# A change to a kernel

A Trainium2 kernel in raw Bass. Each change is traced through the code before it is run; then its result is given, and at the end why.

## The inputs

From the reference program:

~~~python
kernel_name = 'mk_vit_tower_d1_tok_img512_r4_83a207'
~~~

The reference program's inputs, by name, type and shape:

~~~text
x: float32 [64, 3, 112, 112]
L0_tok_W_patch: float32 [768, 128]
L0_tok_b_patch: float32 [128]
L0_tok_pos_embed: float32 [1, 49, 128]
L0_tok_W_coord: float32 [128, 8]
L0_tok_b_coord: float32 [8]
L0_tok_W_spinor: float32 [128, 4]
L0_tok_b_spinor: float32 [4]
L0_tok_W_embed: float32 [8, 128]
L0_tok_b_embed: float32 [128]
L0_tok_ln_gamma: float32 [128]
L0_tok_ln_beta: float32 [128]
L0_tok_W_out: float32 [128, 128]
L0_tok_b_out: float32 [128]
L0_attn_Lambda_re: float32 [128, 64]
L0_attn_Lambda_im: float32 [128, 64]
L0_attn_P: float32 [128, 64, 2]
L0_attn_B: float32 [128, 64, 2]
L0_attn_C: float32 [128, 64, 2]
L0_attn_D: float32 [128]
L0_attn_log_step: float32 [128]
L0_ffn_gate_w: float32 [8, 128]
L0_ffn_gate_b: float32 [8]
L0_ffn_sw1: float32 [2, 512, 128]
L0_ffn_sb1: float32 [2, 512]
L0_ffn_sw2: float32 [2, 128, 512]
L0_ffn_sb2: float32 [2, 128]
L0_ffn_rw1: float32 [8, 512, 128]
L0_ffn_rb1: float32 [8, 512]
L0_ffn_rw2: float32 [8, 128, 512]
L0_ffn_rb2: float32 [8, 128]
~~~

## The kernel

This version passes the check below. Parts that the changes do not touch are left out, as marked.

~~~python
from contextlib import ExitStack
import concourse.bass as bass
from concourse import mybir
F32 = mybir.dt.float32
F32R = mybir.dt.float32r
F16 = mybir.dt.float16
BF16 = mybir.dt.bfloat16
I32 = mybir.dt.int32
U32 = mybir.dt.uint32
ALU = mybir.AluOpType
ACT = mybir.ActivationFunctionType
AX = mybir.AxisListType
B, C, IMG, P = 64, 3, 112, 16
NH = IMG // P
L = NH * NH
D = 128
DC, DS = 8, 4
N = 64
F = 512
FO = F // 128
NS, E = 2, 8
NX = NS + E
T = B * L
PAIR = 2 * L
NPAIR = B // 2
GP = 4
GT = GP * PAIR
NG = T // GT
# ... lines 29 to 35 left out
CONV_H = 16
CONVS = D // CONV_H
HB = 4
HALF = HB // 2
W_OUT = 3
W_CONV = 12
W_END = 17
LN_EPS = 1e-5
KIND = 8
BLK = 256
NB = (2 * T + E * (BLK - 1)) // BLK
SLOTS = NB * BLK
TILES_OF = BLK // 128
NQ = SLOTS // 128
NSH = NG * NS
RA = FO + F
RB = FO * D + D
NJ = NPAIR * 2
# ... lines 54 to 59 stand in the diff
ORDER = list(range(LEAD))
for _i in range(NB):
    ORDER.append(NSH + _i)
    if _i % EVERY == EVERY - 1 and LEAD + _i // EVERY < NSH:
        ORDER.append(LEAD + _i // EVERY)
# ... lines 65 to 70 stand in the diff
NV = V_B1 + NX * FO
def tower(nc, x, W_patch, b_patch, pos_embed, W_coord, b_coord, W_spinor, b_spinor, W_embed, b_embed,
          ln_gamma, ln_beta, W_out, b_out, Lambda_re, Lambda_im, P_, B_, C_, D_, log_step,
          gate_w, gate_b, sw1, sb1, sw2, sb2, rw1, rb1, rw2, rb2, c_ident, c_tan, c_dft, out):
    ctx = ExitStack()
    with ctx:
        base = (nc.sbuf_base + 31) // 32 * 32
        end = {}
        def place(name, shape, region, dt=F32):
            size = 2 if dt in (F16, BF16) else 4
            for n in shape[1:]:
                size *= n
            at = end[region]
            end[region] = (at + size + 31) // 32 * 32
            return nc.alloc_sbuf_tensor_at(name, shape, dt, offset=at)
# ... lines 86 to 88 left out
        def sem(name):
            return ctx.enter_context(nc.semaphore(name))
        at = base
# ... lines 92 to 114 left out
        lim = place("lim", [HP, 128], "su")
        praw = place("praw", [HP, 128, 2], "su")
        braw = place("braw", [HP, 128, 2], "su")
        craw = place("craw", [HP, 128, 2], "su")
        lsraw = place("lsraw", [HP, 2], "su")
        lsrep = place("lsrep", [HP, 2, N], "su")
        kk = place("kk", [L, D, KIND], "a")
        kf = place("kf", [128, CH // 4 * L], "a")
        zeros = place("zeros", [L, D], "su")
        Wp = place("Wp", [128, KT, D], "a")
        wout = place("wout", [D, D], "a")
        wce = place("wce", [D, D], "a")
        assert end["a"] <= base + SA, (end["a"] - base, SA)
        ws1 = place("ws1", [D, NS, 2, F], "w", F32R)
# ... lines 129 to 136 stand in the diff
        region("rk", end["y"], 0)
        yh = place("yh", [D, T], "y", F32R)
        yl = place("yl", [D, T], "y", F32R)
        rk_end = end["y"]
        y32 = [place(f"y32{i}", [D, GT], "y") for i in range(2)]
        acc = place("acc", [D, GT], "y")
        lg, pr, eq, rank = (place(n, [PAIR, NPAIR, E], "y") for n in ("lg", "pr", "eq", "rank"))
        hot = [place(f"hot{i}", [PAIR, NPAIR, E], "y") for i in range(2)]
        red = place("red", [PAIR, NPAIR], "y")
        cwk = [place(f"cwk{i}", [PAIR, NPAIR], "y") for i in range(2)]
        sel = place("sel", [PAIR, E, NPAIR], "y", BF16)
        low = place("low", [PAIR, PAIR], "y", BF16)
        allone = place("allone", [PAIR, PAIR], "y", BF16)
        upto = place("upto", [PAIR, E * NPAIR], "y")
# ... lines 151 to 157 left out
        posi = place("posi", [PAIR, NJ], "y", I32)
        posq = place("posq", [PAIR, NJ], "y", I32)
        qh = place("qh", [PAIR, NJ], "y", F16)
        rh = place("rh", [PAIR, NJ], "y", F16)
        colf = place("colf", [PAIR, 128], "y")
        pidf = place("pidf", [128, 1], "y")
        step256 = place("step256", [PAIR, NCNT], "y")
        nothing = place("nothing", [PAIR, E * NPAIR], "y")
        idf = place("idf", [PAIR, NPAIR], "y")
        idh = place("idh", [PAIR, NPAIR], "y", F16)
        dump = place("dump", [128, NQ], "y")
        inv = place("inv", [128, 2, NQ], "y")
        who = place("who", [128, NQ], "y")
        flag = place("flag", [128, NQ], "y")
        take = place("take", [128, NQ], "y", U32)
        srcf = place("srcf", [128, NQ], "y")
        give = place("give", [128, NQ], "y", U32)
# ... lines 175 to 179 left out
        xg = [place(f"xg{i}", [128, TILES_OF, D], "x") for i in range(AHEAD)]
        x32 = [place(f"x32{i}", [D, BLK], "x") for i in range(2)]
        og = [place(f"og{i}", [128, TILES_OF, D], "x") for i in range(2)]
        rowof = place("rowof", [PAIR, 128, JG], "x", F16)
# ... lines 184 to 198 left out
        raw1 = place("raw1", [128, NX * FO, D], "st")
        raw2 = place("raw2", [D, NX, F], "st")
        cv = [place(f"cv{i}", [128, 4 * PAIR], "cv") for i in range(2)]
        gf = [place(f"gf{i}", [128, FO, GT], "g") for i in range(2)]
        Bm = [place(f"Bm{i}", [PAIR, 128, JG], "g", F16) for i in range(2)]
        Am = [place(f"Am{i}", [PAIR, NQ, JG], "g", F16) for i in range(2)]
        Av = [place(f"Av{i}", [PAIR, NQ, JG], "g", F16) for i in range(2)]
        ym = [place(f"ym{i}", [PAIR, GP, D], "g") for i in range(4)]
        first = place("first", [PAIR, E, NPAIR], "g")
        more = place("more", [PAIR, E, NCNT], "g")
# ... lines 209 to 239 left out
        none = place("none", [PAIR, 2 * GP], "k")
        ones = place("ones", [1, PAIR], "k", F32R)
        bhi = place("bhi", [1, 2, D], "k", F32R)
        blo = place("blo", [1, 2, D], "k", F32R)
        ksb = place("ksb", [L, D], "k")
        rev = place("rev", [PAIR, E], "k")
        assert end["k"] <= nc.sbuf_usable_end, (end["k"], nc.sbuf_usable_end)
        kpad = nc.dram_tensor("kpad", [HB, 2 * L, D // HB], F32).ap()
        yd = nc.dram_tensor("yd", [T, D], F32).ap()
        rd = nc.dram_tensor("rd", [2 * T + SLOTS, D], F32).ap()
        bank = [ctx.enter_context(nc.psum_tensor(f"bank{i}", [128, 512], F32)) for i in range(8)]
        ld_par, ld_tok, ld_vec, ld_wp = sem("ld_par"), sem("ld_tok"), sem("ld_vec"), sem("ld_wp")
        ld_x = [sem(f"ld_x{c}") for c in range(C)]
# ... lines 253 to 260 stand in the diff
        st_zero, st_k, st_out = sem("st_zero"), sem("st_k"), [sem(f"st_out{i}") for i in range(2)]
        st_y = [sem(f"st_y{i}") for i in range(4)]
        lsrep_ready, par_T, ls_T, vec_T = sem("lsrep_ready"), sem("par_T"), sem("ls_T"), sem("vec_T")
        wcT_ready, wce_T, tok_const, s2_ready = sem("wcT_ready"), sem("wce_T"), sem("tok_const"), sem("s2_ready")
        zero_ready, coef_ready, pool_const = sem("zero_ready"), sem("coef_ready"), sem("pool_const")
        bias_ready = sem("bias_ready")
        b_ready, sq_ready, rec_ready, q_ready = (sem(n) for n in ("b_ready", "sq_ready", "rec_ready", "q_ready"))
        cauchy_done, kf_ready, kf_T, kk_ready, at_ready, k_T, k_ready = (sem(n) for n in (
            "cauchy_done", "kf_ready", "kf_T", "kk_ready", "at_ready", "k_T", "k_ready"))
        tp_done = [sem(f"tp_done{i}") for i in range(2)]
        tp_copied = [sem(f"tp_copied{i}") for i in range(2)]
        x_sorted = [sem(f"x_sorted{c}") for c in range(C)]
        proj_done, xT_ready, a_done, mani_read, xtok_ready, xtok_used, xn_ready = (
            [sem(f"{n}{i}") for i in range(2)] for n in
            ("proj_done", "xT_ready", "a_done", "mani_read", "xtok_ready", "xtok_used", "xn_ready"))
        xnT_done, xnT_ready, wout_done, h_ready, u_ready = (
            [sem(f"{n}{i}") for i in range(2)] for n in
            ("xnT_done", "xnT_ready", "wout_done", "h_ready", "u_ready"))
        stats_ready, rstd_ready = ([sem(f"{n}{i}") for i in range(2)] for n in ("stats_ready", "rstd_ready"))
        w_T, w_hi, w_lo, biases_in = sem("w_T"), sem("w_hi"), sem("w_lo"), sem("biases_in")
        conv_done, conv_copied, conv_T, conv_read = sem("conv_done"), sem("conv_copied"), sem("conv_T"), sem("conv_read")
        stats2, rstd2, y_T, yh_ready, yl_ready = (sem(n) for n in ("stats2", "rstd2", "y_T", "yh_ready", "yl_ready"))
        y_ready = [sem(f"y_ready{i}") for i in range(2)]
        gate_done, lg_ready, exp_ready, sel_ready, rank_T = (sem(n) for n in (
            "gate_done", "lg_ready", "exp_ready", "sel_ready", "rank_T"))
        sort_const, sort_tables, own_ready, hot_ready, inv_T, idx_ready = (sem(n) for n in (
            "sort_const", "sort_tables", "own_ready", "hot_ready", "inv_T", "idx_ready"))
        up_done, act_done, split_done, down_done = sem("up_done"), sem("act_done"), sem("split_done"), sem("down_done")
        acc_ready, sum_T, h_added = sem("acc_ready"), sem("sum_T"), sem("h_added")
        tin_done, x_ready, og_ready = (sem(n) for n in ("tin_done", "x_ready", "og_ready"))
        scl_ready, out_ready = sem("scl_ready"), sem("out_ready")
        block = ctx.enter_context(nc.Block())
        def weights(i):
            if i < NS:
                return ws1[:, i, 0, :]
            if i < NX:
                return sta[:, i - NS, FO:FO + F]
            if i < NX + NS:
                return ws2[:, i - NX, :]
            return stb[:, i - NX - NS, 0:FO * D]
        def shared_at(q):
            return 0 <= q < NU and ORDER[q] < NSH
        def routed_at(q):
            return 0 <= q < NU and ORDER[q] >= NSH
        def width(q):
            return GT if ORDER[q] < NSH else BLK
        def bias1(n, o):
# ... lines 308 to 314 stand in the diff
            return v.unsqueeze(0)
        def over_l(v, k):
            return v[:, bass.ds(CH * k, CH)].unsqueeze(2).broadcast_to([128, CH, L])
        def cauchy_b(engine, ops, k):
            ops.tensor_tensor(bT[:, :, :], over_l(s2, k), tan2[:, :].unsqueeze(1).broadcast_to([128, CH, L]), ALU.mult)
            engine.drain()
            ops.tensor_tensor(bT[:, :, :], bT[:, :, :], over_l(par[:, 7, :], k), ALU.subtract).then_inc(b_ready, 1)
        def conv_weights(i):
            return W_CONV + i * (W_END - W_CONV) // CONVS
        def conv_channel(i):
            return (i * CONV_H + D // 2) % D
        def pairs(k, half):
            return bass.ds(2 * GP * k + GP * half, GP)
        @block.sync
        def _(sp_):
            def load_x(k, c):
                src = x[bass.ds(TI * k, TI), c].rearrange("b (p i) w -> b p (i w)", p=NH)
                sp_.dma_start(Xc[c][:, :], src).then_inc(ld_x[c], 16)
            def load(dst, src, s):
                sp_.dma_start(dst, src).then_inc(s, 16)
# ... lines 335 to 339 left out
            load(tan2[:, :], c_tan[0:1, :].broadcast_to([128, L]), ld_tok)
# ... lines 341 to 344 left out
            load(bsp[:, :], rows(b_spinor).broadcast_to([PAIR, DS]), ld_tok)
            load(tcol[:, :], c_tan[1, :].unsqueeze(1), ld_tok)
            load(dft[:, :], c_dft, ld_tok)
            load(gbb[:, :], rows(gate_b).broadcast_to([PAIR, E]), ld_tok)
            sp_.wait_ge(zero_ready, 1)
            sp_.dma_start(kpad[:, L:2 * L, :].rearrange("b l d -> l b d"),
                          zeros[:, :].rearrange("l (b d) -> l b d", b=HB)).then_inc(st_zero, 16)
            sp_.dma_start(skip[L - 1:L, :], D_.unsqueeze(0)).then_inc(ld_skip, 16)
            with sp_.Fori(1, TILES) as k:
                for c in range(C):
                    sp_.wait_ge(x_sorted[c], k)
                    load_x(k, c)
            sp_.wait_ge(bias_ready, 1)
            sp_.wait_ge(st_zero, 16)
            for dst, src in ((raw1[:, 0:NS * FO, :], sw1), (raw1[:, NS * FO:NX * FO, :], rw1)):
                sp_.dma_start(dst, src.rearrange("e (o p) d -> p (e o) d", p=128)).then_inc(ld_raw, 16)
            for dst, src in ((raw2[:, 0:NS, :], sw2), (raw2[:, NS:NX, :], rw2)):
                sp_.dma_start(dst, src.rearrange("e d f -> d e f")).then_inc(ld_raw, 16)
            sp_.wait_ge(st_zero, 16)
            def zero_block(b, lo, hi, s):
                src = kpad[lo:hi, L:2 * L, :].rearrange("b l h -> b (l h)").unsqueeze(0).broadcast_to([L, hi - lo, L * D // HB])
                dst = Tt[b * L:(b + 1) * L, lo:hi, b * L:(b + 1) * L, :].rearrange("m b l h -> m b (l h)")
                sp_.dma_start(dst, src).then_inc(s, 16)
            def toeplitz(block):
                for b in range(2):
                    src = bass.AP(kpad.tensor, block * 2 * L * (D // HB), [[D // HB, L], [1, L * D // HB]])
                    dst = Tt[b * L:(b + 1) * L, block, (1 - b) * L:(2 - b) * L, :].rearrange("m l h -> m (l h)")
                    sp_.dma_start(dst, src).then_inc(ld_toep[block], 16)
            zero_block(0, HALF, HB, ld_zero)
            sp_.wait_ge(cauchy_done, TILES)
            zero_block(1, 0, HB, ld_zero)
            sp_.wait_ge(k_ready, 1)
            sp_.dma_start(kpad[:, 0:L, :].rearrange("b l d -> l b d"), ksb[:, :].rearrange("l (b d) -> l b d", b=HB)).then_inc(st_k, 16)
            sp_.wait_ge(st_k, 16)
            for block in range(HALF, HB):
                toeplitz(block)
            zero_block(0, 0, HALF, ld_zero0)
            for block in range(HALF):
                toeplitz(block)
            for half in range(2):
                sp_.wait_ge(proj_done[half], TILES)
            sp_.dma_start(rbb[:, :, :], rb2.unsqueeze(0).broadcast_to([128, E, D])).then_inc(ld_rbb, 16)
            def store_y(c):
                sp_.wait_ge(y_ready[c % 2], c // 2 + 1)
                dst_ = yd[GT * c:GT * (c + 1), :].rearrange("(p i) d -> i p d", p=GP)
# ... lines 390 to 401 stand in the diff
                        sp_.wait_ge(scattered[i], 16 * TILES_OF * (NB // 2))
                if c >= RKS:
                    sp_.wait_ge(out_ready, c - RKS + 1)
                for k in range(2):
                    part = rd[T * k + GT * c:T * k + GT * (c + 1), :].rearrange("(p i) d -> i p d", p=GP)
                    sp_.dma_start(rk[c % RKS][:, k, :, :], part).then_inc(ld_r[c % RKS], 16)
            def store(c):
                sp_.wait_ge(out_ready, c + 1)
                dst_ = out.rearrange("b l d -> (b l) d")[GT * c:GT * (c + 1), :].rearrange("(p i) d -> i p d", p=GP)
                sp_.dma_start(dst_, osb[c % 2][:, :, :]).then_inc(st_out[c % 2], 16)
            for c in range(NG):
                store_y(c)
            sp_.wait_ge(own_ready, 1)
            sp_.wait_ge(w_hi, 2 * NX)
            sp_.wait_ge(biases_in, 1)
# ... lines 417 to 420 left out
            for c in range(NG):
                store(c)
                if c + RKS < NG:
                    load_routed(c + RKS)
            for i in range(2):
                sp_.wait_ge(st_out[i], 16 * NG // 2)
        @block.gpsimd
        def _(pool):
# ... lines 429 to 431 left out
            for at, src in ((V_BPATCH, rows(b_patch)), (V_GAMMA, rows(ln_gamma)), (V_BETA, rows(ln_beta)), (V_RB2, rb2),
                            (V_SB2, sb2), (V_B1, sb1.rearrange("e (o p) -> (e o) p", p=128)),
                            (V_B1 + NS * FO, rb1.rearrange("e (o p) -> (e o) p", p=128))):
# ... lines 435 to 438 left out
            load(bccol[:, :], b_coord.unsqueeze(1))
# ... lines 440 to 449 left out
            def inv_std(i, n):
                nc.gpsimd.tensor_tensor(rstd[i][:, 0:n], mv[i][:, 0:n, 1], eps[:, 0:n], ALU.add)
# ... lines 452 to 458 left out
            for k in range(TILES + 1):
# ... lines 460 to 465 left out
                        part, cols, turn = slice(64 * b, 64 * b + 64), slice(KIND * b, KIND * (b + 1)), slice(CH * k, CH * (k + 1))
                        nc.gpsimd.tensor_copy(VR[part, :, cols], Vr[part, turn, :])
                        nc.gpsimd.tensor_copy(VQ[part, :, cols], Vq[part, turn, :])
                        pool.drain()
                    pool.wait_ge(rec_ready, k + 1)
                    nc.gpsimd.tensor_tensor(RT[:, :, :], dT[:, :, :], over_l(a1, k), ALU.mult)
                    nc.gpsimd.tensor_tensor(QT[:, :, :], dT[:, :, :], bT[:, :, :], ALU.mult).then_inc(q_ready, 1)
                if k >= 1:
                    pool.wait_ge(stats_ready[1], k)
                    inv_std(1, 2 * GP)
                    shifts(1, 2 * GP).then_inc(rstd_ready[1], 1)
                if k < TILES - 1:
                    pool.drain()
                    cauchy_b(pool, nc.gpsimd, k + 1)
# ... lines 480 to 497 stand in the diff
                G.tensor_tensor(rs2[:, cols], mv2[:, cols, 1], eps[:, 0:GP], ALU.add)
                pool.drain()
                G.tensor_tensor(rs2[:, cols], rs2[:, cols], mhalf[:, 0:GP], ALU.pow)
                pool.drain()
# ... lines 502 to 507 stand in the diff
                for t in range(TILES_OF):
                    at = TILES_OF * i + t
                    G.indirect_dma_start(out=xg[i % AHEAD][:, t, :], out_offset=None, in_=yd[:, :],
                                         in_offset=bass.IndirectOffsetOnAxis(ap=take[:, at:at + 1], axis=0)).then_inc(gathered[i % AHEAD], 16)
            def scatter(i):
                pool.wait_ge(og_ready, i + 1)
                for t in range(TILES_OF):
                    at = TILES_OF * i + t
                    G.indirect_dma_start(out=rd[:, :], out_offset=bass.IndirectOffsetOnAxis(ap=give[:, at:at + 1], axis=0),
                                         in_=og[i % 2][:, t, :], in_offset=None).then_inc(scattered[i % 2], 16)
            pool.wait_ge(idx_ready, 1)
            for i in range(4):
                pool.wait_ge(st_y[i], 16 * NG // 4)
# ... lines 521 to 527 left out
        def _(act):
# ... lines 529 to 538 left out
            def keep_sums(k):
                act.wait_ge(kf_T, k + 1)
                nc.scalar.copy(kk[:, bass.ds(2 * CH * k, 2 * CH), :].rearrange("p (c two) v -> p c (two v)", two=2),
# ... lines 542 to 611 left out
            for i in range(CONVS):
# ... lines 613 to 634 left out
            def gelu(q):
                n = ORDER[q]
                for o in range(FO):
                    act.wait_ge(up_done, FO * q + o + 1)
                    if o == 0 and q >= 2:
                        act.wait_ge(down_done, q - 1)
                    nc.scalar.activation(gf[q % 2][:, o, 0:width(q)], bank[o][:, 0:width(q)], ACT.Gelu, bias=bias1(n, o)).then_inc(act_done, 1)
            def total(c):
                act.wait_ge(down_done, AT[NS * c + NS - 1] + 1)
# ... lines 644 to 659 left out
            for q in range(NU):
                if shared_at(q - 1) and ORDER[q - 1] % NS == NS - 1:
                    total(ORDER[q - 1] // NS)
                if 2 * q + 1 < NG:
                    high_y(2 * q + 1)
                if 2 * q + 4 < NG:
                    norm(2 * q + 4)
                if q == S_EXP:
# ... lines 668 to 671 left out
                if 2 * q + 2 < NG:
                    high_y(2 * q + 2)
            for c in range(NG):
                scale_routed(c)
        @block.vector
        def _(dve):
            V = nc.vector
            dve.wait_ge(ld_par, 16 * 7)
            V.tensor_copy(lsrep[:, :, :], lsraw[:, :].unsqueeze(2).broadcast_to([HP, 2, N])).then_inc(lsrep_ready, 1)
# ... lines 681 to 687 left out
            def cauchy_r(k):
                dve.wait_ge(sq_ready, k + 1)
                V.tensor_tensor(dT[:, :, :], dT[:, :, :], over_l(a2, k), ALU.add)
# ... lines 691 to 699 left out
            def evacuate_x(k, half, first):
# ... lines 701 to 703 left out
                V.tensor_tensor(xT[half][:, :].rearrange("p (b h w) -> p b h w", b=HR // NH, h=NH),
                                bank[2 + half][:, 0:GT].rearrange("p (w b h) -> p b h w", w=NH, h=NH),
                                posb[:, :].rearrange("p (h w) -> p h w", h=NH).unsqueeze(1).broadcast_to([D, HR // NH, NH, NH]),
                                ALU.add).then_inc(xT_ready[half], 1)
            def spinors(k):
                dve.wait_ge(a_done[1], k + 1)
                V.tensor_tensor(sp[:, :, :], bank[7][0:PAIR, GT:GT + 2 * GP * DS].rearrange("p (g s) -> p g s", s=DS),
                                bsp[:, :].unsqueeze(1).broadcast_to([PAIR, 2 * GP, DS]), ALU.add)
# ... lines 712 to 714 left out
                V.tensor_reduce(k0[:, :], sp[:, :, :], AX.X, ALU.add)
                dve.drain()
            def enhance(k, half):
                dve.wait_ge(xtok_ready[half], k + 1)
                for g in range(GP):
                    last = V.scalar_tensor_tensor(xe[half][:, g, :], bank[4 + half][0:PAIR, g * D:(g + 1) * D],
                                                  k0[:, GP * half + g:GP * half + g + 1], xtok[half][:, g, :], ALU.mult, ALU.add)
# ... lines 722 to 743 left out
            def root_products():
                dve.wait_ge(kk_ready, TILES)
                tt(0, r01, r10, ALU.mult); tt(1, i01, i10, ALU.mult); tt(2, r01, i10, ALU.mult); tt(3, i01, r10, ALU.mult)
                V.tensor_scalar(t[4], r11, 1.0, None, ALU.add); tt(5, i11, i11, ALU.mult)
                dve.drain()
                tt(6, t[0], t[1], ALU.subtract); tt(7, t[2], t[3], ALU.add); tt(8, t[4], t[4], ALU.mult)
                dve.drain()
            def at_roots():
                tt(8, t[8], t[5], ALU.add); tt(0, t[6], t[4], ALU.mult); tt(1, t[7], i11, ALU.mult)
                tt(2, t[7], t[4], ALU.mult); tt(3, t[6], i11, ALU.mult)
                dve.drain()
                V.reciprocal(t[8], t[8]); tt(0, t[0], t[1], ALU.add); tt(2, t[2], t[3], ALU.subtract)
# ... lines 756 to 763 left out
                V.tensor_tensor(t[11], t[2], t[3], ALU.add).then_inc(at_ready, 1)
# ... lines 765 to 768 left out
            def expert_biases():
                V.tensor_copy(sta[:, :, 0:FO], vcol[:, V_B1 + FO * NS:V_B1 + FO * NX].rearrange("p (e o) -> p e o", o=FO))
                dve.wait_ge(ld_rbb, 16)
                V.tensor_copy(stb[:, :, FO * D:RB], rbb[:, :, :]).then_inc(biases_in, 1)
# ... lines 773 to 800 left out
            for i in range(7):
                V.tensor_tensor(Vr[:, :, i], prod[:, 2 * i, :], prod[:, 2 * i + 1, :], ALU.subtract if i in (1, 3, 5) else ALU.add)
# ... lines 803 to 812 left out
            V.tensor_scalar(posb[:, :], bank[5][:, 64:64 + L], vcol[:, V_BPATCH:V_BPATCH + 1], None, ALU.add)
            V.tensor_tensor(sb2s[:, :], vcol[:, V_SB2:V_SB2 + 1], vcol[:, V_SB2 + 1:V_SB2 + 2], ALU.add)
# ... lines 815 to 817 left out
            V.tensor_tensor(brow[:, 0, :], brow[:, 0, :], bank[6][0:1, D:2 * D], ALU.add).then_inc(tok_const, 1)
# ... lines 819 to 838 left out
            for i in range(CONVS):
                dve.wait_ge(conv_T, i + 1)
                part = h[:, :, conv_channel(i):conv_channel(i) + CONV_H]
                V.tensor_tensor(part, part, bank[4 + i % 3][0:PAIR, :].rearrange("p (c g) -> p g c", c=CONV_H),
                                ALU.add).then_inc(conv_read, 1)
# ... lines 844 to 863 left out
            def add_shared(c):
                dve.wait_ge(sum_T, c + 1)
                part = h[:, GP * c:GP * (c + 1), :]
                V.tensor_tensor(part, part, bank[5][0:PAIR, :].rearrange("p (g d) -> p g d", g=GP), ALU.add).then_inc(h_added, 1)
            def wide(v):
                return v[:, :].unsqueeze(2).broadcast_to([PAIR, NPAIR, E])
            def gate_logits():
                dve.wait_ge(gate_done, NG)
                V.tensor_tensor(lg[:, :, :], bank[7][0:PAIR, 0:NPAIR * E].rearrange("p (g e) -> p g e", e=E),
                                gbb[:, :].unsqueeze(1).broadcast_to([PAIR, NPAIR, E]), ALU.add)
# ... lines 874 to 877 left out
            def pick(k, values):
# ... lines 879 to 882 left out
                V.tensor_tensor(rank[:, :, :], eq[:, :, :], rev[:, :].unsqueeze(1).broadcast_to([PAIR, NPAIR, E]), ALU.mult)
# ... lines 884 to 888 left out
            def gate_probs():
                dve.wait_ge(exp_ready, 1)
                V.tensor_reduce(red[:, :], pr[:, :, :], AX.X, ALU.add)
# ... lines 892 to 897 left out
            def gate_second():
                V.scalar_tensor_tensor(lg[:, :, :], hot[0][:, :, :], -2.0, pr[:, :, :], ALU.mult, ALU.add)
                dve.drain()
                pick(1, lg)
                V.tensor_tensor(sel[:, :, :], hot[0][:, :, :].rearrange("t p e -> t e p"),
                                hot[1][:, :, :].rearrange("t p e -> t e p"), ALU.add).then_inc(sel_ready, 1)
            def sort_places():
                dve.wait_ge(rank_T, 1)
                before, here = bank[7][0:PAIR, 0:E * NPAIR], bank[7][0:PAIR, E * NPAIR:2 * E * NPAIR]
                V.tensor_tensor_scan(upto[:, :], here, nothing[:, :], 0.0, ALU.add, ALU.max)
# ... lines 908 to 913 left out
                V.tensor_tensor(more[:, :, :], cnt[:, :].unsqueeze(2).broadcast_to([PAIR, E, NCNT]),
                                step256[:, :].unsqueeze(1).broadcast_to([PAIR, E, NCNT]), ALU.is_gt)
                dve.drain()
                V.tensor_reduce(blocks[:, :], more[:, :, :], AX.X, ALU.add)
                dve.drain()
                V.tensor_tensor_scan(bupto[:, :], blocks[:, :], nothing[:, 0:E], 0.0, ALU.add, ALU.max)
                dve.drain()
                V.tensor_tensor(owner[:, :, :], colf[0:1, 0:NB].unsqueeze(2).broadcast_to([1, NB, E]),
                                bupto[0:1, :].unsqueeze(1).broadcast_to([1, NB, E]), ALU.is_ge)
                V.tensor_tensor(blocks[:, :], bupto[:, :], blocks[:, :], ALU.subtract)
                dve.drain()
                V.tensor_reduce(ownsum[:, :], owner[:, :, :], AX.X, ALU.add)
                V.scalar_tensor_tensor(shiftby[:, :], blocks[:, :], float(BLK), start, ALU.mult, ALU.subtract)
                dve.drain()
                V.tensor_scalar(ownint[:, :], ownsum[:, :], float(E - 1), None, ALU.min).then_inc(own_ready, 1)
                V.tensor_tensor(first[:, :, :], first[:, :, :], shiftby[:, :].unsqueeze(2).broadcast_to([PAIR, E, NPAIR]), ALU.add)
                dve.drain()
                V.tensor_tensor(first[:, :, :].rearrange("t e p -> t (e p)"), first[:, :, :].rearrange("t e p -> t (e p)"), before, ALU.add)
# ... lines 932 to 935 left out
                for k, of_ in enumerate((eq, rank)):
                    V.tensor_reduce(pos[:, k, :], of_[:, :, :], AX.X, ALU.add)
# ... lines 938 to 946 left out
            def one_hots(g):
                b, js = g % 2, slice(JG * g, JG * (g + 1))
                if g >= 2:
                    dve.wait_ge(inv_T, g - 1)
                V.tensor_tensor(Bm[b][:, :, :], rowof[:, :, :], rh[:, js].unsqueeze(1).broadcast_to([PAIR, 128, JG]), ALU.is_equal)
                V.tensor_tensor(Am[b][:, :, :], rowof[:, 0:NQ, :], qh[:, js].unsqueeze(1).broadcast_to([PAIR, NQ, JG]), ALU.is_equal)
                dve.drain()
                ids = idh[:, JG * (g % 2):JG * (g % 2 + 1)]
                V.tensor_tensor(Av[b][:, :, :], Am[b][:, :, :], ids.unsqueeze(1).broadcast_to([PAIR, NQ, JG]), ALU.mult).then_inc(hot_ready, 1)
            def slot_tokens():
                dve.wait_ge(inv_T, NJ // JG)
                V.tensor_copy(inv[:, :, :], bank[6][:, 0:2 * NQ].rearrange("p (k q) -> p k q", k=2))
                dve.drain()
                V.tensor_tensor(who[:, :], inv[:, 0, :], inv[:, 1, :], ALU.add)
                V.tensor_scalar(inv[:, 1, :], inv[:, 1, :], 0.0, float(T), ALU.not_equal, ALU.mult)
                dve.drain()
                V.tensor_scalar(flag[:, :], who[:, :], 0.0, None, ALU.is_gt)
                V.scalar_tensor_tensor(inv[:, 0, :], who[:, :], 0.0, dump[:, :], ALU.is_equal, ALU.mult)
                dve.drain()
                V.scalar_tensor_tensor(srcf[:, :], who[:, :], float(T // 2), flag[:, :], ALU.add, ALU.subtract)
                V.tensor_tensor(inv[:, 0, :], inv[:, 0, :], inv[:, 1, :], ALU.add)
                dve.drain()
                V.tensor_copy(take[:, :], srcf[:, :])
                V.tensor_tensor(give[:, :], srcf[:, :], inv[:, 0, :], ALU.add).then_inc(idx_ready, 1)
            def keep_x(i):
                dve.wait_ge(tin_done, i + 1)
                if i >= 2:
                    dve.wait_ge(up_done, FO * (AT[NSH + i - 2] + 1))
                V.tensor_copy(x32[i % 2][:, :], bank[6][:, 0:BLK]).then_inc(x_ready, 1)
            def rows_out(i):
                dve.wait_ge(down_done, AT[NSH + i] + 1)
# ... lines 978 to 984 stand in the diff
                    p = GP * c + g
                    V.scalar_tensor_tensor(h[:, p, :], rk[c % RKS][:, 1, g, :], cwk[1][:, p:p + 1], h[:, p, :], ALU.mult, ALU.add)
                dve.drain()
                dve.wait_ge(scl_ready, c + 1)
                if c >= 2:
                    dve.wait_ge(st_out[c % 2], 16 * (c // 2))
                V.tensor_tensor(osb[c % 2][:, :, :], h[:, GP * c:GP * (c + 1), :], scl[c % 2][:, :, :], ALU.add).then_inc(out_ready, 1)
            for c in range(4):
                second_stats(c)
            dve.wait_ge(sort_const, 1)
            V.tensor_scalar(low[:, :], colf[:, 0:PAIR], pidf[0:PAIR, 0:1], None, ALU.is_gt)
            V.tensor_copy(idh[:, :], idf[:, :]).then_inc(sort_tables, 1)
            norm(1)
            low_y(0)
            norm(3)
            for q in range(NU):
                if shared_at(q - 2) and ORDER[q - 2] % NS == NS - 1:
                    add_shared(ORDER[q - 2] // NS)
                if routed_at(q - 1):
                    rows_out(ORDER[q - 1] - NSH)
                if q == AT[NSH] - 1:
                    keep_x(0)
                if routed_at(q + 1) and ORDER[q + 1] - NSH < NB - 1:
                    keep_x(ORDER[q + 1] - NSH + 1)
                for c in (2 * q + 4, 2 * q + 5):
                    if c < NG:
                        second_stats(c)
                if 2 * q + 1 < NG:
                    low_y(2 * q + 1)
                if 2 * q + 5 < NG:
# ... lines 1015 to 1029 stand in the diff
                    add_shared(c)
            if ORDER[NU - 1] >= NSH:
                rows_out(ORDER[NU - 1] - NSH)
            for c in range(NG):
                combine(c)
        @block.tensor
        def _(pe):
            MM, TP = nc.tensor.matmul, nc.tensor.transpose
            def to_columns(dst, src):
                rows_ = src.shape[0]
                return TP(dst, src, ident[0:rows_, 0:rows_])
            pe.wait_ge(ld_par, 16 * 7)
            for i, src in enumerate((praw[:, :, 0], praw[:, :, 1], braw[:, :, 0], braw[:, :, 1], craw[:, :, 0], craw[:, :, 1],
                                     lre[:, :], lim[:, :])):
# ... lines 1044 to 1060 left out
            def project(k, t, first):
# ... lines 1062 to 1066 left out
                for half in range(2):
                    last = MM(bank[2 + half][:, 0:GT], Wp[:, t, :], patchT[:, t, :, half * HR:(half + 1) * HR],
# ... lines 1069 to 1071 left out
            def add_bias(dst, i):
                for n, part in enumerate((bhi, blo)):
                    MM(dst[0:PAIR, :], ones[:, :], part[:, i, :].unsqueeze(1).broadcast_to([1, GP, D]), start=n == 0, stop=False)
            def embed(k, half, first):
# ... lines 1076 to 1080 left out
                for g in range(GP):
                    tok = xT[half][:, g * PAIR:(g + 1) * PAIR]
                    MM(bank[4 + half][0:PAIR, g * D:(g + 1) * D], tok, wce[:, :], start=False, stop=g == GP - 1)
                    at = GT + DS * (GP * half + g)
                    MM(bank[7][0:PAIR, at:at + DS], tok, wsp[:, :], start=True, stop=True)
                    last = TP(bank[6 - 4 * half][0:PAIR, g * D:(g + 1) * D], tok, ident[:, :])
                last.then_inc(a_done[half], 1)
            def cauchy(k):
                pe.wait_ge(q_ready, k + 1)
                for i in range(CH):
                    group, quarter = i // 4, i % 4
                    dst = bank[3][32 * quarter:32 * quarter + 2 * KIND, group * L:(group + 1) * L]
                    MM(dst, VR[:, i, :], RT[:, i, :], start=True, stop=False, tile_position=(0, 32 * quarter))
                    last = MM(dst, VQ[:, i, :], QT[:, i, :], start=False, stop=True, tile_position=(0, 32 * quarter))
# ... lines 1095 to 1106 left out
            def project_out(k, half):
# ... lines 1108 to 1110 left out
                for g in range(GP):
                    last = MM(bank[4 + half][0:PAIR, g * D:(g + 1) * D], xnT[half][:, g * PAIR:(g + 1) * PAIR], wout[:, :],
                              start=False, stop=g == GP - 1)
                last.then_inc(wout_done[half], 1)
            def tile(k, first):
# ... lines 1116 to 1136 left out
                if first:
                    pe.wait_ge(wcT_ready, 1)
                    MM(bank[6][:, 0:D], wcT[:, :], we[:, :], start=True, stop=True)
                    MM(bank[6][0:1, D:2 * D], bccol[:, :], we[:, :], start=True, stop=True).then_inc(wce_T, 1)
# ... lines 1141 to 1148 left out
            def transpose_weights(lo, hi):
                for i in range(lo, hi):
# ... lines 1151 to 1154 left out
                    for o in range(FO):
                        src = raw1[:, i * FO + o, :] if i < NX else raw2[:, i - NX, o * 128:(o + 1) * 128]
                        last = to_columns(bank[i % 3][:, o * 128:(o + 1) * 128], src)
                    last.then_inc(w_T, 1)
            def convolve(i):
# ... lines 1160 to 1162 left out
                if i == CONVS // 2:
# ... lines 1164 to 1166 left out
                for c in range(CONV_H):
                    slot, quarter = c // 4, c % 4
                    last = MM(bank[3 + 4 * (i % 2)][quarter * NPAIR:(quarter + 1) * NPAIR, slot * PAIR:(slot + 1) * PAIR],
# ... lines 1170 to 1172 left out
            def transpose_conv(i):
                pe.wait_ge(conv_copied, i + 1)
                if i >= 3:
                    pe.wait_ge(conv_read, i - 2)
# ... lines 1177 to 1190 left out
            MM(bank[3][0:L, 384:512], dft[:, 0:L], kt[:, 10, :], start=True, stop=False)
            MM(bank[3][0:L, 384:512], dft[:, L:2 * L], kt[:, 11, :], start=False, stop=False)
            MM(bank[3][0:L, 384:512], ident[0:L, 0:L], skip[:, :], start=False, stop=True).then_inc(k_T, 1)
# ... lines 1194 to 1199 left out
            for i in range(CONVS):
# ... lines 1201 to 1204 left out
            transpose_conv(CONVS - 1)
            transpose_weights(W_END, 2 * NX)
            def transpose_y(c):
                pe.wait_ge(y_ready[c % 2], c // 2 + 1)
                if c == 0:
                    pe.wait_ge(conv_read, CONVS)
# ... lines 1211 to 1215 left out
            def gate(c):
                pe.wait_ge(yh_ready, c + 1)
                for g in range(GP):
                    p = GP * c + g
                    last = MM(bank[7][0:PAIR, p * E:(p + 1) * E], y32[c % 2][:, g * PAIR:(g + 1) * PAIR], gwT[:, :], start=True, stop=True)
                last.then_inc(gate_done, 1)
            def three(dst_, hi_w, lo_w, hi_x, lo_x, start, stop):
                MM(dst_, hi_w, hi_x, start=start, stop=False)
                MM(dst_, hi_w, lo_x, start=False, stop=False)
                return MM(dst_, lo_w, hi_x, start=False, stop=stop)
            def up(q):
                n = ORDER[q]
                i, c = n - NSH, n // NS
                if n < NSH:
# ... lines 1230 to 1236 stand in the diff
                    part = slice(o * 128, (o + 1) * 128)
                    if n < NSH:
# ... lines 1239 to 1245 stand in the diff
                begin, last_ = n % NS == 0, n % NS == NS - 1
                if begin and n >= NS:
                    pe.wait_ge(acc_ready, n // NS)
                for o in range(FO):
                    pe.wait_ge(act_done, FO * q + o + 1)
                    last = MM(bank[4][:, 0:GT], ws2[:, n % NS, o * D:(o + 1) * D], gf[q % 2][:, o, :], start=begin and o == 0,
                              stop=last_ and o == FO - 1)
# ... lines 1253 to 1265 stand in the diff
                pe.wait_ge(acc_ready, c + 1)
                if c >= 1:
                    pe.wait_ge(h_added, c)
                for g in range(GP):
                    last = TP(bank[5][0:PAIR, g * D:(g + 1) * D], acc[:, g * PAIR:(g + 1) * PAIR], ident[:, :])
                last.then_inc(sum_T, 1)
            def count_places():
                pe.wait_ge(sel_ready, 1)
                pe.wait_ge(sort_tables, 1)
                moved = sel[:, :, :].rearrange("t e p -> t (e p)")
                MM(bank[7][0:PAIR, 0:E * NPAIR], low[:, :], moved, start=True, stop=True)
                MM(bank[7][0:PAIR, E * NPAIR:2 * E * NPAIR], allone[:, :], moved, start=True, stop=True).then_inc(rank_T, 1)
            def invert(g):
                pe.wait_ge(hot_ready, g + 1)
                b, k = g % 2, g // 2
                for j in range(JG):
                    last = MM(bank[6][:, NQ * k:NQ * (k + 1)], Bm[b][:, :, j], Av[b][:, :, j],
                              start=b == 0 and j == 0, stop=b == 1 and j == JG - 1)
                last.then_inc(inv_T, 1)
            def transpose_in(i):
                pe.wait_ge(gathered[i % AHEAD], 16 * TILES_OF * (i // AHEAD + 1))
                if i == 0:
                    pe.wait_ge(idx_ready, 1)
                if i >= 1:
                    pe.wait_ge(x_ready, i)
                for t in range(TILES_OF):
                    last = TP(bank[6][:, 128 * t:128 * (t + 1)], xg[i % AHEAD][:, t, :], ident[:, :])
                last.then_inc(tin_done, 1)
            transpose_y(0)
            gate(0)
            pe.wait_ge(w_hi, 2 * NX)
            pe.wait_ge(w_lo, NS)
            up(0)
# ... lines 1299 to 1308 stand in the diff
                    up(q + 1)
                if routed_at(q + 1) and ORDER[q + 1] - NSH < NB - 1:
                    transpose_in(ORDER[q + 1] - NSH + 1)
                if 2 * q + 2 < NG:
                    transpose_y(2 * q + 2)
                if 2 * q + 1 < NG:
                    gate(2 * q + 1)
                if shared_at(q):
                    down_shared(q)
                else:
                    down_routed(q)
                if 2 * q + 2 < NG:
                    gate(2 * q + 2)
                if shared_at(q - 1) and ORDER[q - 1] % NS == NS - 1:
# ... lines 1323 to 1356 left out
~~~

## The check

Each version is built for the chip and then run in the instruction-level simulator with its race detector on. The run must end, and the outputs must be finite and agree with the reference within bounds. A version can fail by a data race, a semaphore race, a deadlock, NaN or inf, wrong values, a read of memory that it has not written, or a refusal by the build. The simulator fills memory that was never written with NaN and refuses most reads of bytes that still belong to an earlier tile.

## Change 1, to the kernel above

~~~diff
--- before.py
+++ after.py
@@ -54,6 +54,7 @@
 JG = 16
 NCNT = (T + BLK - 1) // BLK
 AHEAD = 4
+WB = 3
 RKS = 4
 LEAD = 12
 EVERY = 6
@@ -65,6 +66,8 @@
 AT = {n: q for q, n in enumerate(ORDER)}
 NU = len(ORDER)
 S_EXP = 4
+S_COUNT = 6
+S_TURN = 7
 V_BPATCH, V_GAMMA, V_BETA, V_RB2 = 0, 1, 2, 3
 V_SB2 = V_RB2 + E
 V_B1 = V_SB2 + NS
@@ -129,8 +132,8 @@
         sta = place("sta", [128, E, RA], "w")
         ws2 = place("ws2", [128, NS, FO * D], "w")
         stb = place("stb", [128, E, RB], "w")
-        wba = [place(f"wba{i}", [128, RA], "w") for i in range(2)]
-        wbb = [place(f"wbb{i}", [128, RB], "w") for i in range(2)]
+        wba = [place(f"wba{i}", [128, RA], "w") for i in range(WB)]
+        wbb = [place(f"wbb{i}", [128, RB], "w") for i in range(WB)]
         rbb = place("rbb", [128, E, D], "w")
         assert end["w"] <= base + SA, (end["w"] - base, SA)
         Tt = place("Tt", [PAIR, HB, PAIR, D // HB], "b")
@@ -253,8 +256,8 @@
         ld_raw, ld_skip, ld_zero, ld_zero0 = sem("ld_raw"), sem("ld_skip"), sem("ld_zero"), sem("ld_zero0")
         ld_rbb = sem("ld_rbb")
         ld_toep = [sem(f"ld_toep{i}") for i in range(HB)]
-        ld_wa = [sem(f"ld_wa{i}") for i in range(2)]
-        ld_wb = [sem(f"ld_wb{i}") for i in range(2)]
+        ld_wa = [sem(f"ld_wa{i}") for i in range(WB)]
+        ld_wb = [sem(f"ld_wb{i}") for i in range(WB)]
         gathered = [sem(f"gathered{i}") for i in range(AHEAD)]
         scattered = [sem(f"scattered{i}") for i in range(2)]
         ld_r = [sem(f"ld_r{i}") for i in range(RKS)]
@@ -308,7 +311,7 @@
             if n < NSH:
                 at = V_B1 + FO * (n % NS) + o
                 return vcol[:, at:at + 1]
-            return wba[(n - NSH) % 2][:, o:o + 1]
+            return wba[(n - NSH) % WB][:, o:o + 1]
         def tokens(c):
             return bass.ds(GT * c, GT)
         def rows(v):
@@ -390,12 +393,12 @@
                 sp_.dma_start(dst_, ym[c % 4][:, :, :]).then_inc(st_y[c % 4], 16)
             def load_weights(i):
                 e = sp_.value_load(ownint[0:1, i:i + 1], min_val=0, max_val=E - 1)
-                if i >= 2:
-                    sp_.wait_ge(act_done, FO * (AT[NSH + i - 2] + 1))
-                sp_.dma_start(wba[i % 2][:, :], sta[:, bass.ds(e, 1), :].rearrange("p e f -> p (e f)")).then_inc(ld_wa[i % 2], 16)
-                if i >= 2:
-                    sp_.wait_ge(og_ready, i - 1)
-                sp_.dma_start(wbb[i % 2][:, :], stb[:, bass.ds(e, 1), :].rearrange("p e f -> p (e f)")).then_inc(ld_wb[i % 2], 16)
+                if i >= WB:
+                    sp_.wait_ge(act_done, FO * (AT[NSH + i - WB] + 1))
+                sp_.dma_start(wba[i % WB][:, :], sta[:, bass.ds(e, 1), :].rearrange("p e f -> p (e f)")).then_inc(ld_wa[i % WB], 16)
+                if i >= WB:
+                    sp_.wait_ge(og_ready, i - WB + 1)
+                sp_.dma_start(wbb[i % WB][:, :], stb[:, bass.ds(e, 1), :].rearrange("p e f -> p (e f)")).then_inc(ld_wb[i % WB], 16)
             def load_routed(c):
                 if c == 0:
                     for i in range(2):
@@ -480,18 +483,19 @@
                 if k < TILES:
                     pool.wait_ge(stats_ready[0], k + 1)
                     inv_std(0, 2 * GP).then_inc(rstd_ready[0], 1)
-            pool.wait_ge(conv_read, CONVS)
+            def sort_constants():
+                pool.wait_ge(conv_read, CONVS)
+                G.iota(colf[:, :], [[1, 128]], base=0, channel_multiplier=0, allow_small_or_imprecise_dtypes=True)
+                G.iota(pidf[:, :], [[0, 1]], base=0, channel_multiplier=1, allow_small_or_imprecise_dtypes=True)
+                G.iota(step256[:, :], [[BLK, NCNT]], base=0, channel_multiplier=0, allow_small_or_imprecise_dtypes=True)
+                for half in range(2):
+                    G.iota(idf[:, 16 * half:16 * (half + 1)], [[PAIR, 16]], base=half - (1 - half) * T // 2, channel_multiplier=1,
+                           allow_small_or_imprecise_dtypes=True)
+                G.iota(dump[:, :], [[128, NQ]], base=2 * T - T // 2, channel_multiplier=1, allow_small_or_imprecise_dtypes=True)
+                G.iota(rowof[:, :, :], [[1, 128], [0, JG]], base=0, channel_multiplier=0, allow_small_or_imprecise_dtypes=True)
+                G.memset(nothing[:, :], 0.0)
+                G.memset(allone[:, :], 1.0).then_inc(sort_const, 1)
             G = nc.gpsimd
-            G.iota(colf[:, :], [[1, 128]], base=0, channel_multiplier=0, allow_small_or_imprecise_dtypes=True)
-            G.iota(pidf[:, :], [[0, 1]], base=0, channel_multiplier=1, allow_small_or_imprecise_dtypes=True)
-            G.iota(step256[:, :], [[BLK, NCNT]], base=0, channel_multiplier=0, allow_small_or_imprecise_dtypes=True)
-            for half in range(2):
-                G.iota(idf[:, 16 * half:16 * (half + 1)], [[PAIR, 16]], base=half - (1 - half) * T // 2, channel_multiplier=1,
-                       allow_small_or_imprecise_dtypes=True)
-            G.iota(dump[:, :], [[128, NQ]], base=2 * T - T // 2, channel_multiplier=1, allow_small_or_imprecise_dtypes=True)
-            G.iota(rowof[:, :, :], [[1, 128], [0, JG]], base=0, channel_multiplier=0, allow_small_or_imprecise_dtypes=True)
-            G.memset(nothing[:, :], 0.0)
-            G.memset(allone[:, :], 1.0).then_inc(sort_const, 1)
             for c in range(NG):
                 pool.wait_ge(stats2, c + 1)
                 cols = slice(GP * c, GP * (c + 1))
@@ -502,6 +506,8 @@
                 G.tensor_tensor(sf2[:, cols], mv2[:, cols, 0], rs2[:, cols], ALU.mult)
                 pool.drain()
                 G.tensor_tensor(sf2[:, cols], none[:, 0:GP], sf2[:, cols], ALU.subtract).then_inc(rstd2, 1)
+                if c == 3:
+                    sort_constants()
             def gather(i):
                 if i >= AHEAD:
                     pool.wait_ge(tin_done, i - AHEAD + 1)
@@ -978,7 +984,7 @@
                 if i >= 2:
                     dve.wait_ge(scattered[i % 2], 16 * TILES_OF * (i // 2))
                 V.tensor_tensor(og[i % 2][:, :, :], bank[7][:, 0:BLK].rearrange("p (t d) -> p t d", d=D),
-                                wbb[i % 2][:, FO * D:RB].unsqueeze(1).broadcast_to([128, TILES_OF, D]), ALU.add).then_inc(og_ready, 1)
+                                wbb[i % WB][:, FO * D:RB].unsqueeze(1).broadcast_to([128, TILES_OF, D]), ALU.add).then_inc(og_ready, 1)
             def combine(c):
                 dve.wait_ge(ld_r[c % RKS], 32 * (c // RKS + 1))
                 for g in range(GP):
@@ -1015,15 +1021,13 @@
                     norm(2 * q + 5)
                 if 2 * q + 2 < NG:
                     low_y(2 * q + 2)
-                if q == S_EXP:
+                if q == NG // 2 - 1:
                     gate_logits()
                     gate_probs()
-                if q == S_EXP + 1:
                     gate_second()
                     sort_places()
-                if S_EXP + 2 <= q < S_EXP + 6:
-                    one_hots(q - S_EXP - 2)
-                if q == S_EXP + 6:
+                    for g in range(NJ // JG):
+                        one_hots(g)
                     slot_tokens()
             for c in range(NG):
                 if AT[NS * c + NS - 1] >= NU - 2:
@@ -1230,7 +1234,7 @@
                     pe.wait_ge(yl_ready, c + 1)
                 else:
                     pe.wait_ge(x_ready, i + 1)
-                    pe.wait_ge(ld_wa[i % 2], 16 * (i // 2 + 1))
+                    pe.wait_ge(ld_wa[i % WB], 16 * (i // WB + 1))
                 for o in range(FO):
                     if q >= 1:
                         pe.wait_ge(act_done, FO * (q - 1) + o + 1)
@@ -1239,7 +1243,7 @@
                         last = three(bank[o][:, 0:GT], ws1[:, n % NS, 0, part], ws1[:, n % NS, 1, part], yh[:, tokens(c)], yl[:, tokens(c)],
                                      True, True)
                     else:
-                        last = MM(bank[o][:, 0:BLK], wba[i % 2][:, FO + o * 128:FO + (o + 1) * 128], x32[i % 2][:, :], start=True, stop=True)
+                        last = MM(bank[o][:, 0:BLK], wba[i % WB][:, FO + o * 128:FO + (o + 1) * 128], x32[i % 2][:, :], start=True, stop=True)
                     last.then_inc(up_done, 1)
             def down_shared(q):
                 n = ORDER[q]
@@ -1253,13 +1257,13 @@
                 last.then_inc(down_done, 1)
             def down_routed(q):
                 i = ORDER[q] - NSH
-                pe.wait_ge(ld_wb[i % 2], 16 * (i // 2 + 1))
+                pe.wait_ge(ld_wb[i % WB], 16 * (i // WB + 1))
                 if i >= 1:
                     pe.wait_ge(og_ready, i)
                 pe.wait_ge(act_done, FO * (q + 1))
                 for t in range(TILES_OF):
                     for o in range(FO):
-                        last = MM(bank[7][:, D * t:D * (t + 1)], gf[q % 2][:, o, 128 * t:128 * (t + 1)], wbb[i % 2][:, o * D:(o + 1) * D],
+                        last = MM(bank[7][:, D * t:D * (t + 1)], gf[q % 2][:, o, 128 * t:128 * (t + 1)], wbb[i % WB][:, o * D:(o + 1) * D],
                                   start=o == 0, stop=o == FO - 1)
                 last.then_inc(down_done, 1)
             def transpose_sum(c):
@@ -1299,10 +1303,10 @@
             for q in range(NU):
                 if 2 * q + 1 < NG:
                     transpose_y(2 * q + 1)
-                if q == S_EXP + 2:
+                if q == S_COUNT:
                     count_places()
-                if S_EXP + 3 <= q < S_EXP + 7:
-                    invert(q - S_EXP - 3)
+                if S_TURN <= q < S_TURN + NJ // JG:
+                    invert(q - S_TURN)
                 if q == AT[NSH] - 1:
                     transpose_in(0)
                 if q + 1 < NU:
~~~

### Trace

**Step 1. Hunks in order.**
- Constants: new `WB = 3`, `S_COUNT = 6`, `S_TURN = 7`.
- `wba`, `wbb`: two slots become `WB` slots in region "w".
- `ld_wa`, `ld_wb`: `WB` semaphores each.
- `bias1`: routed bias column from `wba[(n - NSH) % WB]`.
- `load_weights`: guards move from 2 to `WB`; waits on `act_done` and `og_ready`.
- gpsimd: the iotas and memsets become `sort_constants()`, called after `rstd2` of c == 3; the `conv_read` wait moves with them.
- `rows_out`: `wbb[i % WB]`.
- vector loop: gate, sort, `one_hots` and `slot_tokens` all move into `q == NG // 2 - 1`.
- PE `up`, `down_routed`: slots and semaphore counts by `WB`.
- PE loop: `count_places` at `S_COUNT`, `invert` from `S_TURN`.

**Step 2. Numbers.** L = 49, T = 3136, PAIR = 98, NPAIR = 32, NG = 8, NSH = 16. NB = 8312 // 256 = 32, NJ = 64, NJ // JG = 4. `ORDER` is 0..11, then 16..21, 12, 22..27, 13, and so on. AT[16] = 12 and NU = 48. `S_COUNT` equals the old S_EXP + 2 = 6 and `S_TURN` the old S_EXP + 3 = 7, so the PE's schedule does not move. Only the vector engine's schedule does: the old one did the gate at q = 4, `sort_places` at q = 5, `one_hots(0..3)` at q = 6..9 and `slot_tokens` at q = 10. The new one does all of it at q = 3.

**Step 3. Third weight slot.** Does a load overwrite a slot still in use? For i = 3, slot 0: the wait is `act_done >= FO * (AT[16] + 1)` = 52, which means `gelu(12)` has finished. That covers the bias read and, because gelu follows `up_done`, the PE's read of `wba[0]`. For `wbb[0]` the wait is `og_ready >= 1`, incremented by `rows_out(0)`, which itself waits for `down_done`; both readers of `wbb[0]` are covered. Middle, i = 16: slot 1, AT[16 + 13], `og_ready >= 14`, which is block 13, the previous user of slot 1. Last, i = 31: slot 1, `og_ready >= 29`, block 28. Semaphore counts: `ld_wa[i % WB]` reaches 16 * (i // 3 + 1), so i = 0 needs 16, i = 3 needs 32 and i = 31 needs 176 (blocks 1, 4, ..., 31 are 11 loads). Each slot has its own semaphore and one load in flight, so the Trainium skill's DMA page warning about two DMAs sharing one semaphore does not bite. All readers use `% WB`; none is left at `% 2`.

**Step 4. Space.** One more pair adds 2080 + 2560 = 4640 bytes to region "w". The test is `assert end["w"] <= base + SA`, and `SA` is in left-out lines, so the total against the limit cannot be formed. It stays a small open risk.

**Step 5. `sort_constants` after c == 3.** Does the vector engine wait for it too early? It runs `second_stats(0..3)` and then `dve.wait_ge(sort_const, 1)`. The gpsimd loop needs only `stats2 >= 4` to reach c == 3, so that wait is met. `G = nc.gpsimd` is bound before the call. The `conv_read` wait still precedes the writes, so the aliasing guard of these buffers is kept. `norm(1)` on vector comes after this wait, and nothing printed in gpsimd up to c == 3 needs it.

**Step 6. Vector q = 3: can the gate be reached?** In q = 3 the vector engine first does `add_shared(0)`, since ORDER[1] = 1 is odd. It needs `sum_T >= 1`, given by `transpose_sum(0)` at PE q = 2. `h_added` becomes 1. Then `low_y(7)`, then `gate_logits`, waiting `gate_done >= 8`. PE `gate(7)` sits in PE q = 3 after `up(4)`; `up(4)` needs `act_done` from `gelu(3)` and `yl_ready >= 3`, already given by `low_y(2)` at vector q = 0. `yh_ready >= 8` comes from `high_y(7)`, at act q = 3. So `gate_done` reaches 8.

**Step 7. `exp_ready`.** Act issues its part at `q == S_EXP` = 4 (its body is left out; the name suggests the exponent). Before it stands `total(1)`, waiting `down_done >= 4`, met by PE `down_shared(3)` at q = 3. Nothing printed there needs vector work after q = 3, so the gate passes and `gate_second` raises `sel_ready`.

**Step 8. `rank_T`.** `sort_places` waits for `count_places`, at the start of PE q = 6. PE q = 4: `down_shared(4)` needs `acc_ready >= 2`, from `total(1)`. At its end `transpose_sum(1)` (ORDER[3] = 3) needs `h_added >= 1`, met by `add_shared(0)`. PE q = 5 has no `transpose_sum`, as ORDER[4] is even. PE q = 6 runs `count_places` first, `rank_T` becomes 1, and the vector engine goes on, still in its q = 3.

**Step 9. `one_hots` against `invert`.** `one_hots(0)` and `one_hots(1)` need no `inv_T`. For g = 2 the line is `dve.wait_ge(inv_T, g - 1)`, so `inv_T >= 1`, which `invert(0)` gives at PE q = 7. Can the PE reach q = 7? The rest of PE q = 6 is `up(7)`, `down_shared(6)` and then, since ORDER[5] = 5 is odd, the branch for `transpose_sum(2)`. The call line itself is left out, but this condition names c = 5 // 2 = 2, and the vector's `add_shared` uses the same pairing one trip later.
`transpose_sum(2)` has `if c >= 1: pe.wait_ge(h_added, c)`, that is `h_added >= 2`.

**Step 10. Who raises `h_added` to 2?** Only `add_shared(1)`, which the vector runs where `shared_at(q - 2)` and ORDER[q - 2] = 3, so at vector q = 5. The vector is inside q = 3, at `one_hots(2)`, waiting `inv_T >= 1`. The PE is at the end of q = 6, waiting `h_added >= 2`, with `invert(0)` behind it in its in-order stream. Each waits on the other and no other engine raises either semaphore. In the old order `add_shared(1)` at vector q = 5 came before `one_hots(0)` at q = 6, so the cycle did not exist.

**Step 11. Remaining places.** The PE's use of banks 6 and 7 is at the same trips as before, so no new PE order arises there. `slot_tokens` waits `inv_T >= 4`, which is PE q = 10, and would close the same cycle even without `one_hots(2)`.

**Step 12. Weighing.** The cycle of steps 9 and 10 holds on every schedule, because both streams are in program order and each wait has a single source. The space assertion of region "w" would come earlier at build, but nothing printed shows that it fails. The slot rotation and the moved constants close. The forecast is a hang, with PE on `h_added` and vector on `inv_T`.

Verdict before the run: it deadlocks (chance of passing: 4 in 100).

### Result

The version deadlocked.

~~~text
DeadlockException: Deadlock detected!
simulate(): machine quiescent with 42 timeline(s) still parked — deadlock:
  core 0 I-1354: parked on SemWait { wait: SyncWait { sync_type: semaphore, id: 223, ant_name: Some("idx_ready"), wait_mode: sem_ge_imm, wait_value: Some(1), wait_reg: None }, receive_overhead_ns: 8 }
  core 0 I-2305: parked on SemWait { wait: SyncWait { sync_type: semaphore, id: 224, ant_name: Some("up_done"), wait_mode: sem_ge_imm, wait_value: Some(33), wait_reg: None }, receive_overhead_ns: 4 }
  core 0 I-3357: parked on SemWait { wait: SyncWait { sync_type: semaphore, id: 222, ant_name: Some("inv_T"), wait_mode: sem_ge_imm, wait_value: Some(1), wait_reg: None }, receive_overhead_ns: 7 }
  core 0 I-4650: parked on SemWait { wait: SyncWait { sync_type: semaphore, id: 230, ant_name: Some("h_added"), wait_mode: sem_ge_imm, wait_value: Some(2), wait_reg: None }, receive_overhead_ns: 29 }
[cut]
~~~

## Trying a fix

Steps 9 and 10 found this. I-3357, `inv_T` 1, is the vector's `one_hots(2)` in its q = 3; I-4650, `h_added` 2, is the PE's `transpose_sum(2)`. `up_done` 33 and `idx_ready` 1 wait behind them. Step 11's wait in `slot_tokens` must move too.

~~~diff
--- before.py
+++ after.py
@@ -1027,6 +1027,10 @@
                     gate_second()
                     sort_places()
-                    for g in range(NJ // JG):
+                    for g in range(2):
                         one_hots(g)
+                if q == S_COUNT - 1:
+                    for g in range(2, NJ // JG):
+                        one_hots(g)
+                if q == S_TURN:
                     slot_tokens()
             for c in range(NG):
~~~

At vector q = 5, `add_shared(1)` now precedes the waits for `inv_T` 1 and 2, met at PE q = 7 and 8. At q = 7, `add_shared(2)` raises `h_added` to 3, so `transpose_sum(3)` finishes and PE q = 10 gives `inv_T` 4. The gate, the sort and two `one_hots` calls keep their early place. The remaining risk is a race in left-out aliasing of the larger region "w", or a left-out wait of the scalar engine; both seem small. Chance of passing: 85 in 100.

The patched version passed the check.

The pass confirms that the new order ends with right values and no reported race, so the forecast's risk in left-out aliasing of region "w" did not show; it was not run on a chip. The patch cures the fault. It gives up `one_hots(2)`, `one_hots(3)` and `slot_tokens` at vector trip 3, moved to trips 5 and 7. No run tested the two moves singly.

## Why change 1 failed

The rule that decides the case is in the code: each engine's stream runs in program order, so an increment issued behind a parked wait cannot release what that wait depends on. In the passing kernel `one_hots(0)` began at vector trip 6, after `add_shared(1)`, and `slot_tokens` ran at trip 10, after `add_shared(2)`.

A chip would hang as well: the Trainium skill's page on debugging hangs lists unsatisfiable semaphore waits as a cause.

The trace in hindsight. The forecast of a hang was right, and steps 9 and 10 decided it.

Step 2 is false in "Only the vector engine's schedule does": the diff also moves the Pool engine's constants, into `sort_constants()` after c == 3, as step 1 lists. The counts recheck, among them 52, 176 and 4640 bytes.

The first result settles step 4: the program was built, so the region assertion held. It also settles step 5, since the vector engine got past `sort_const`, and steps 6 to 8, since it got past `gate_done`, `exp_ready` and `rank_T`.

Step 7 rested on the left-out act body, and steps 6, 8 and 9 on the left-out `transpose_sum` call line. The second wait that step 11 named, in `slot_tokens` at trip 3, moved to trip 7 in the patched version.

To carry over. When work with semaphore waits is moved to an earlier trip of one engine's loop, list what that engine issues between the new place and the old one, and check whether the engine it now waits for, or any engine which that one waits for in turn, needs any of it first.
